# Graph attention layer with gated branches, residual and layer normalisation

A Trainium2 kernel in raw Bass, and a series of changes to it. Each change is traced through the code, then its result is given.

The 2048 rows are handled as 8 chunks of two 128-row blocks; block q is `c * CHUNK_BLOCKS + b`, and buffers such as `den_b`, `den`, `mix` and `y` hold one slot per `b`. The tensor engine transposes the adjacency in groups of four tiles and accumulates three products per block in the six banks of `sums`. The scalar engine copies the transposed groups into `left` (`copy_group`) and applies the Sigmoids (`gate_ab`, `squash`); the vector engine builds the masked operands (`gate`), combines the sums (`from_a`, `from_bc`) and normalises (`statistics`). GpSimd adds the residual and computes the reciprocal root in `finish`, and the sync engine loads adjacency chunks and stores rows. Each engine runs its own stream of prologue and loop, with a tail on all but GpSimd, ordered by semaphores that count up per block or per group, so a threshold such as `q + 1` names one block.

## The reference

~~~python
import numpy as np
import jax
import jax.numpy as jnp
def _softmax(x, axis=-1):
    return jax.nn.softmax(x, axis=axis)
def _gelu(x):
    return jax.nn.gelu(x, approximate=True)
def _silu(x):
    return jax.nn.silu(x)
def _sigmoid(x):
    return jax.nn.sigmoid(x)
def _layernorm(x, axis=-1, eps=1e-05):
    m = jnp.mean(x, axis=axis, keepdims=True)
    v = jnp.var(x, axis=axis, keepdims=True)
    return (x - m) / jnp.sqrt(v + eps)
def _scatter_add(tgt, idx, src, axis=0):
    return tgt.at[idx].add(src)
def _segment_sum(src, seg, n):
    return jax.ops.segment_sum(src, seg, n)
kernel_name = 'mk_adj_resnorm_d1_adj_r2_9131c3'
def setup_inputs(seed: int=0):
    np.random.seed(seed)
    _w = jnp.asarray
    def _rec_inputs():
        import jax
        import jax.numpy as jnp
        _gk = jax.random.key(seed)
        x = -0.0005963 + 1.001 * jax.random.normal(jax.random.fold_in(_gk, 1), (2048, 256), jnp.float32)
        _a = jax.random.bernoulli(jax.random.fold_in(_gk, 2), 0.00390625, (2048, 2048))
        _af = _a.astype(jnp.float32)
        adj = _af
        return (x, adj)
    x, adj = _rec_inputs()
    def _L0_gnn_setup():
        import jax, jax.numpy as jnp
        import numpy as np
        N = 3072
        D_IN = 256
        D_OUT = 256
        DENSITY = 0.005
        key = jax.random.key(seed)
        ks = jax.random.split(key, 12)
        x = jax.random.normal(ks[0], (N, D_IN), dtype=jnp.float32)
        adj_a = (jax.random.uniform(ks[1], (N, N)) < DENSITY).astype(jnp.float32)
        adj_b = (jax.random.uniform(ks[2], (N, N)) < DENSITY).astype(jnp.float32)
        W_sa = jax.random.normal(ks[3], (D_IN, D_OUT), dtype=jnp.float32) * (1.414 / np.sqrt(D_IN + D_OUT))
        a_sa = jax.random.normal(ks[4], (1, 2 * D_OUT), dtype=jnp.float32) * (1.414 / np.sqrt(1 + 2 * D_OUT))
        stdv = 1.0 / np.sqrt(D_OUT)
        W_gcnb = jax.random.uniform(ks[5], (D_IN, D_OUT), minval=-stdv, maxval=stdv, dtype=jnp.float32)
        b_gcnb = jax.random.uniform(ks[6], (D_OUT,), minval=-stdv, maxval=stdv, dtype=jnp.float32)
        s = 1.0 / np.sqrt(2 * D_IN)
        Wa = jax.random.uniform(ks[7], (1, 2 * D_IN), minval=-s, maxval=s, dtype=jnp.float32)
        ba = jax.random.uniform(ks[8], (1,), minval=-s, maxval=s, dtype=jnp.float32)
        Wb = jax.random.uniform(ks[9], (1, 2 * D_IN), minval=-s, maxval=s, dtype=jnp.float32)
        bb = jax.random.uniform(ks[10], (1,), minval=-s, maxval=s, dtype=jnp.float32)
        return {'x': x, 'adj_a': adj_a, 'adj_b': adj_b, 'W_sa': W_sa, 'a_sa': a_sa, 'W_gcnb': W_gcnb, 'b_gcnb': b_gcnb, 'Wa': Wa, 'ba': ba, 'Wb': Wb, 'bb': bb}
    _L0_gnn_all = _L0_gnn_setup()
    _L0_gnn_in = {k: v for k, v in _L0_gnn_all.items() if k in ('W_sa', 'a_sa', 'W_gcnb', 'b_gcnb', 'Wa', 'ba', 'Wb', 'bb')}
    del _L0_gnn_all
    return {'x': x, 'adj': adj, 'L0_gnn_W_sa': _L0_gnn_in['W_sa'], 'L0_gnn_a_sa': _L0_gnn_in['a_sa'], 'L0_gnn_W_gcnb': _L0_gnn_in['W_gcnb'], 'L0_gnn_b_gcnb': _L0_gnn_in['b_gcnb'], 'L0_gnn_Wa': _L0_gnn_in['Wa'], 'L0_gnn_ba': _L0_gnn_in['ba'], 'L0_gnn_Wb': _L0_gnn_in['Wb'], 'L0_gnn_bb': _L0_gnn_in['bb']}
def reference(x, adj, L0_gnn_W_sa, L0_gnn_a_sa, L0_gnn_W_gcnb, L0_gnn_b_gcnb, L0_gnn_Wa, L0_gnn_ba, L0_gnn_Wb, L0_gnn_bb):
    import jax
    import jax.numpy as jnp
    def _L0_gnn_ref(x, adj_a, adj_b, W_sa, a_sa, W_gcnb, b_gcnb, Wa, ba, Wb, bb):
        import jax, jax.numpy as jnp
        import numpy as np
        N = 3072
        D_IN = 256
        D_OUT = 256
        DENSITY = 0.005
        type_sum_a = adj_a @ x
        type_sum_b = adj_b @ x
        attn_a = jax.nn.sigmoid(jnp.concatenate([type_sum_a, x], axis=1) @ Wa.T + ba)
        attn_b = jax.nn.sigmoid(jnp.concatenate([type_sum_b, x], axis=1) @ Wb.T + bb)
        h = x @ W_sa
        Hd = h.shape[1]
        s_left = h @ a_sa[0, :Hd]
        s_right = h @ a_sa[0, Hd:]
        scores = s_left[:, None] + s_right[None, :]
        e = jnp.where(adj_a != 0, jnp.exp(-jax.nn.leaky_relu(scores, 0.01)), 0.0)
        attn = e / (jnp.sum(e, axis=1, keepdims=True) + 1e-05)
        x_a = attn @ h
        x_b = adj_b @ (x @ W_gcnb) + b_gcnb
        return jax.nn.sigmoid(attn_a * x_a + attn_b * x_b)
    x = _layernorm(x + _L0_gnn_ref(x, adj, adj, L0_gnn_W_sa, L0_gnn_a_sa, L0_gnn_W_gcnb, L0_gnn_b_gcnb, L0_gnn_Wa, L0_gnn_ba, L0_gnn_Wb, L0_gnn_bb), axis=-1)
    return x
_drawn_inputs = setup_inputs
def setup_inputs(seed=0):
    import zlib
    import numpy as np
    out = dict(_drawn_inputs(seed))
    spreads = {}
    factors = {'L0_gnn_a_sa': 2.762, 'L0_gnn_b_gcnb': 8.0, 'L0_gnn_Wa': 2.769}
    for name, (base, spread) in spreads.items():
        noise = np.random.default_rng([zlib.crc32(name.encode()), seed]).standard_normal(out[name].shape)
        drawn = base * np.exp(spread * noise) if base else spread * noise
        out[name] = jnp.asarray(drawn.astype(out[name].dtype))
    for name, factor in factors.items():
        out[name] = (out[name] * factor).astype(out[name].dtype)
    return out
~~~

## The kernel

This version passes the check below.

~~~python
from contextlib import ExitStack
import concourse.bass as bass
from concourse import mybir
P = 128
F32 = mybir.dt.float32
BF16 = mybir.dt.bfloat16
FP16 = mybir.dt.float16
I32 = mybir.dt.int32
ALU = mybir.AluOpType
ACT = mybir.ActivationFunctionType
AX_X = mybir.AxisListType.X
SLOPE = 0.01
DEN_EPS = 1e-5
LN_EPS = 1e-5
EXP_ROOM = 80.0
ROW_SIZE = 8192.0
EXPONENT = 0x7F800000
CHUNK_BLOCKS = 2
GROUP = 4
def build(nc, x, adj, w_sa, a_sa, w_gcnb, b_gcnb, wa, ba, wb, bb, out):
    n, d = x.shape
    T = n // P
    KH = d // P
    CI = CHUNK_BLOCKS * P
    CHUNKS = n // CI
    GROUPS = T // GROUP
    RC = d + 4
    MC = d + 2
    FROM_G, FROM_H = 0, 1
    S_LEFT, S_RIGHT = d + 2, d + 3
    LOOP_PAIRS = (CHUNKS - 2) // 2
    MATS = 3
    x_v = x.rearrange("(t p) d -> p t d", p=P)
    adj_v = adj.rearrange("(q p) m -> q p m", p=P)
    out_v = out.rearrange("(q p) d -> q p d", p=P)
    with ExitStack() as ctx:
        def sb(name, shape, dt):
            return ctx.enter_context(nc.sbuf_tensor(name, shape, dt))
        def sem(name):
            return ctx.enter_context(nc.semaphore(name))
        x_sb = sb("x_sb", [P, T, d], F32)
        adj_raw = sb("adj_raw", [P, 2, CHUNK_BLOCKS, n], F32)
        left = sb("left", [P, 2, MATS, T, CI], BF16)
        right = sb("right", [P, MATS, T, 2, MC], FP16)
        s_left_row = sb("s_left_row", [P, n], F32)
        proj = sb("proj", [P, T, 2, RC], F32)
        w_all = sb("w_all", [P, 2, KH, RC], F32)
        b_bc = sb("b_bc", [P, d], F32)
        gate_b = sb("gate_b", [P, 2], F32)
        xT = sb("xT", [P, 2, d], F32)
        ident_f = sb("ident_f", [P, P], F32)
        ident_b = sb("ident_b", [P, P], BF16)
        ones = sb("ones", [P, P], F32)
        w_left = sb("w_left", [P, KH, P], F32)
        w_max = sb("w_max", [P, 2], F32)
        x_max = sb("x_max", [P, T], F32)
        row_bound = sb("row_bound", [P, T], F32)
        row_top = sb("row_top", [P, T], F32)
        row_pow = sb("row_pow", [P, T], F32)
        row_inv = sb("row_inv", [P, T], F32)
        left_c = sb("left_c", [P, T], F32)
        s_clip = sb("s_clip", [P, T, 2], F32)
        s_neg = sb("s_neg", [P, T], F32)
        u_raw = sb("u_raw", [P, 2, T], F32)
        q_raw = sb("q_raw", [P, T], F32)
        p_raw = sb("p_raw", [P, T], F32)
        p_top = sb("p_top", [P, T], BF16)
        p_rec = sb("p_rec", [P, T], F32)
        p_rest = sb("p_rest", [P, T], F32)
        scale = sb("scale", [P, MATS, T], F32)
        uv = sb("uv", [P, T, 2], F32)
        gate_x = sb("gate_x", [P, T, 2], F32)
        z = sb("z", [P, 2, 2], F32)
        attn = sb("attn", [P, 2, 2], F32)
        den_b = sb("den_b", [P, 2, 1], F32)
        den = sb("den", [P, 2, 1], F32)
        rden = sb("rden", [P, 2, 1], F32)
        alpha = sb("alpha", [P, 2, 2], F32)
        xb = sb("xb", [P, 2, d], F32)
        mix = sb("mix", [P, 2, d], F32)
        y = sb("y", [P, 2, d], F32)
        stats = sb("stats", [P, 2, 6], F32)
        mean_var = sb("mean_var", [P, 2, 2], F32)
        var_eps = sb("var_eps", [P, 2, 1], F32)
        minus_half = sb("minus_half", [P, 1], F32)
        rstd = sb("rstd", [P, 2, 1], F32)
        y_out = sb("y_out", [P, 2, d], F32)
        a_bc = y[:, :, :].rearrange("p b d -> p (b d)")
        a_prod = mix[:, 0, :]
        tp_bank = [ctx.enter_context(nc.psum_tensor(f"tp_bank{i}", [P, 512], F32)) for i in range(2)]
        sums = ctx.enter_context(nc.psum_tensor("sums", [P, 2 * MATS, 512], F32))
        acc = [sums[:, i, :] for i in range(2 * MATS)]
        x_bank = tp_bank[0]
        proj_bank = [acc[1], acc[2]]
        first_bank = [acc[4], tp_bank[1]]
        s_bank = acc[5]
        w_loaded = sem("w_loaded")
        w_sa_loaded = sem("w_sa_loaded")
        a_loaded = sem("a_loaded")
        small_loaded = sem("small_loaded")
        x_loaded = [sem(f"x_loaded{g}") for g in range(GROUPS)]
        adj_loaded = [sem(f"adj_loaded{i}") for i in range(2)]
        consts_zeroed = sem("consts_zeroed")
        consts_ready = sem("consts_ready")
        w_left_ready = sem("w_left_ready")
        w_max_part = sem("w_max_part")
        w_max_ready = sem("w_max_ready")
        pad_ready = sem("pad_ready")
        w_vecs_ready = sem("w_vecs_ready")
        xT_in_psum = sem("xT_in_psum")
        xT_ready = sem("xT_ready")
        proj_in_psum = sem("proj_in_psum")
        proj_ready = sem("proj_ready")
        cols = sem("cols")
        clip_ready = sem("clip_ready")
        exps_ready = sem("exps_ready")
        scale_a_ready = sem("scale_a_ready")
        scale_bc_ready = sem("scale_bc_ready")
        u_ready = sem("u_ready")
        high_ready = [sem(f"high_ready{m}") for m in range(MATS)]
        low_ready = [sem(f"low_ready{m}") for m in range(MATS)]
        s_row_in_psum = sem("s_row_in_psum")
        s_row_ready = sem("s_row_ready")
        adjT_in_psum = sem("adjT_in_psum")
        a_ready = sem("a_ready")
        ac_ready = sem("ac_ready")
        b_ready = sem("b_ready")
        c_ready = sem("c_ready")
        a_sums_ready = sem("a_sums_ready")
        sums_ready = sem("sums_ready")
        sums_read = sem("sums_read")
        z_ready = sem("z_ready")
        row0_loaded = sem("row0_loaded")
        attn_ready = sem("attn_ready")
        den_b_ready = sem("den_b_ready")
        den_ready = sem("den_ready")
        rden_ready = sem("rden_ready")
        alpha_ready = sem("alpha_ready")
        xb_gated_ready = sem("xb_gated_ready")
        mix_b_ready = sem("mix_b_ready")
        sig_ready = sem("sig_ready")
        y_ready = sem("y_ready")
        stats_ready = sem("stats_ready")
        mean_var_ready = sem("mean_var_ready")
        var_eps_ready = sem("var_eps_ready")
        rstd_ready = sem("rstd_ready")
        out_ready = sem("out_ready")
        out_stored = [sem(f"out_stored{b}") for b in range(2)]
        def adj_bf16(par, b, t):
            words = adj_raw[:, par, b, :].bitcast(BF16).rearrange("p (m two) -> p m two", two=2)
            return words[:, t * P:(t + 1) * P, 1]
        def group_count(c, g):
            return 2 * g + c + 1 if isinstance(c, int) and c < 2 else c * GROUPS + g + 1
        def gate_count(c, g):
            turns = [(0, 0), (1, 0), (0, 1), (1, 1), (0, 2), (0, 3), (1, 2), (1, 3)]
            return turns.index((c, g)) + 1 if isinstance(c, int) and c < 2 else c * GROUPS + g + 1
        def is_first(c):
            return isinstance(c, int) and c == 0
        def tp_slot(bank, u):
            return bank[:, :].bitcast(BF16)[:, u * CI:(u + 1) * CI]
        block = ctx.enter_context(nc.Block())
        @block.sync
        def _(sp):
            def load_adj(c, par):
                for b in range(CHUNK_BLOCKS):
                    sp.dma_start(adj_raw[:, par, b, :], adj_v[bass.ds(c * CHUNK_BLOCKS + b, 1), :, :]
                                 .rearrange("q p m -> p (q m)")).then_inc(adj_loaded[par], 16)
            def store_chunk(c):
                for b in range(CHUNK_BLOCKS):
                    sp.wait_ge(out_ready, c * CHUNK_BLOCKS + b + 1)
                    sp.dma_start(out_v[bass.ds(c * CHUNK_BLOCKS + b, 1), :, :].rearrange("q p d -> p (q d)"),
                                 y_out[:, b, :]).then_inc(out_stored[b], 16)
            def step(c, par, load):
                if load:
                    sp.wait_ge(adjT_in_psum, (c + 2) * GROUPS)
                    load_adj(c + 3, 1 - par)
                store_chunk(c)
            def load_x(t0, t1, done):
                sp.dma_start(x_sb[:, t0:t1, :], x_v[:, t0:t1, :]).then_inc(done, 16)
            load_x(0, 1, row0_loaded)
            sp.dma_start(w_all[:, FROM_G, :, 0:d], w_gcnb.rearrange("(k p) n -> p k n", p=P)).then_inc(w_loaded, 16)
            sp.dma_start(w_all[:, FROM_H, :, 0:d], w_sa.rearrange("(k p) n -> p k n", p=P)).then_inc(w_sa_loaded, 16)
            sp.dma_start(a_bc, a_sa[0, :].partition_broadcast(P)).then_inc(a_loaded, 16)
            load_x(1, GROUP, x_loaded[0])
            for g in range(1, GROUPS):
                load_x(g * GROUP, (g + 1) * GROUP, x_loaded[g])
            load_adj(0, 0)
            load_adj(1, 1)
            sp.wait_ge(adjT_in_psum, group_count(0, GROUPS - 1))
            load_adj(2, 0)
            with sp.Fori(0, (CHUNKS - 4) // 2) as k:
                for par in range(2):
                    step(2 * k + par, par, True)
            for c in range(CHUNKS - 4, CHUNKS):
                step(c, c % 2, c + 3 < CHUNKS)
            for b in range(CHUNK_BLOCKS):
                sp.wait_ge(out_stored[b], 16 * CHUNKS)
        @block.tensor
        def _(pe):
            pe.wait_ge(consts_ready, 2)
            def transpose_x(t):
                if t == 0:
                    pe.wait_ge(row0_loaded, 16)
                elif t % GROUP == 0 or t == 1:
                    pe.wait_ge(x_loaded[t // GROUP], 16)
                if t:
                    pe.wait_ge(xT_ready, t)
                for k in range(KH):
                    mm = nc.tensor.transpose(x_bank[:, k * P:(k + 1) * P],
                                             x_sb[:, t, k * P:(k + 1) * P], ident_f[:, :])
                mm.then_inc(xT_in_psum, 1)
            def project(t):
                pe.wait_ge(xT_ready, t + 1)
                for part in (FROM_G, FROM_H):
                    if t:
                        pe.wait_ge(proj_ready, 2 * t - 1 + part)
                    for k in range(KH):
                        mm = nc.tensor.matmul(proj_bank[part][:, 0:RC], xT[:, t % 2, k * P:(k + 1) * P],
                                              w_all[:, part, k, :], start=(k == 0), stop=(k == KH - 1))
                    mm.then_inc(proj_in_psum, 1)
            def spread_s_left(t):
                if t % GROUP == 0 and t:
                    pe.wait_ge(s_row_ready, t // GROUP)
                for k in range(KH):
                    mm = nc.tensor.matmul(s_bank[:, (t % GROUP) * P:(t % GROUP + 1) * P], w_left[:, k, :],
                                          xT[:, t % 2, k * P:(k + 1) * P], start=(k == 0), stop=(k == KH - 1))
                mm.then_inc(s_row_in_psum, 1)
            def transpose_group(c, par, rnd, g, bank):
                if g == 0:
                    pe.wait_ge(adj_loaded[par], 16 * CHUNK_BLOCKS * rnd)
                for u in range(GROUP):
                    for b in range(CHUNK_BLOCKS):
                        mm = nc.tensor.transpose(tp_slot(bank, u)[:, b * P:(b + 1) * P],
                                                 adj_bf16(par, b, g * GROUP + u), ident_b[:, :])
                mm.then_inc(adjT_in_psum, 1)
            def products_a(g):
                pe.wait_ge(a_ready, group_count(0, g))
                for t in range(g * GROUP, (g + 1) * GROUP):
                    pe.wait_ge(high_ready[0], t + 1)
                    pe.wait_ge(low_ready[0], t + 1)
                    for b in range(CHUNK_BLOCKS):
                        for half in range(2):
                            mm = nc.tensor.matmul(acc[b * MATS][:, 0:MC], left[:, 0, 0, t, b * P:(b + 1) * P],
                                                  right[:, 0, t, half, :], start=(t == 0 and half == 0),
                                                  stop=(t == T - 1 and half == 1))
                if g == GROUPS - 1:
                    mm.then_inc(a_sums_ready, CHUNK_BLOCKS)
            def first_group(c, g):
                if g:
                    pe.wait_ge(ac_ready, group_count(c, g - 1))
                transpose_group(c, c, 1, g, first_bank[c])
            transpose_x(0)
            pe.wait_ge(w_loaded, 16 * 3)
            pe.wait_ge(pad_ready, 1)
            for t in range(T):
                if t + 1 < T:
                    transpose_x(t + 1)
                if t == 0:
                    pe.wait_ge(w_vecs_ready, 2 * KH)
                project(t)
                if t == 0:
                    pe.wait_ge(w_left_ready, KH)
                spread_s_left(t)
                g = t // GROUP - 1
                if g >= 0 and t % GROUP in (0, 2):
                    first_group(t % GROUP // 2, g)
                if g >= 1 and t % GROUP == 2:
                    products_a(g - 1)
            for c in range(2):
                first_group(c, GROUPS - 1)
            products_a(GROUPS - 2)
            products_a(GROUPS - 1)
            def product(c, par, b, m, first):
                for t in range(T):
                    g = t // GROUP
                    if b == 0 and t % GROUP == 0:
                        pe.wait_ge((a_ready, b_ready, c_ready)[m], (gate_count if m else group_count)(c, g))
                    if first:
                        pe.wait_ge(high_ready[m], t + 1)
                        pe.wait_ge(low_ready[m], t + 1)
                    for half in range(2):
                        mm = nc.tensor.matmul(acc[b * MATS + m][:, 0:MC],
                                              left[:, par, m, t, b * P:(b + 1) * P],
                                              right[:, m, t, half, :],
                                              start=(t == 0 and half == 0), stop=(t == T - 1 and half == 1))
                if m == 0:
                    mm.then_inc(a_sums_ready, 1)
                if m == MATS - 1:
                    mm.then_inc(sums_ready, 1)
            def next_group(k, par, g):
                pe.wait_ge(ac_ready, (2 * k + par + 1) * GROUPS + g - 1)
                transpose_group(2 * k + par + 1, 1 - par, k + par + 1, g, tp_bank[g % 2])
            def step(k, par, nxt):
                c = 2 * k + par
                for b in range(CHUNK_BLOCKS):
                    for m in range(MATS):
                        if nxt and b * MATS + m < GROUPS:
                            next_group(k, par, b * MATS + m)
                        if m == 0:
                            pe.wait_ge(sums_read, c * CHUNK_BLOCKS + b - 1)
                        product(c, par, b, m, False)
            pe.wait_ge(proj_ready, 2 * T)
            pe.wait_ge(s_row_ready, GROUPS)
            for m in (1, 2):
                for b in range(CHUNK_BLOCKS):
                    product(0, 0, b, m, b == 0)
            step(0, 1, True)
            with pe.Fori(1, LOOP_PAIRS) as k:
                for par in range(2):
                    step(k, par, True)
            step(LOOP_PAIRS, 0, True)
            step(LOOP_PAIRS, 1, False)
        @block.scalar
        def _(act):
            for col, row in ((d, wa), (d + 1, wb)):
                act.dma_start(w_all[:, :, :, col:col + 1],
                              row.rearrange("a (s k p) -> p s k a", p=P, k=KH),
                              allow_slow_non_contiguous=True).then_inc(w_loaded, 16)
            act.dma_start(b_bc[:, :], b_gcnb.partition_broadcast(P)).then_inc(small_loaded, 16)
            act.dma_start(gate_b[:, 0:1], ba.partition_broadcast(P)).then_inc(small_loaded, 16)
            act.dma_start(gate_b[:, 1:2], bb.partition_broadcast(P)).then_inc(small_loaded, 16)
            def copy_xT(t):
                act.wait_ge(xT_in_psum, t + 1)
                if t >= 2:
                    act.wait_ge(s_row_in_psum, t - 1)
                nc.scalar.activation(xT[:, t % 2, :], x_bank[:, 0:d], ACT.Copy).then_inc(xT_ready, 1)
            def copy_proj(t):
                for part in (FROM_G, FROM_H):
                    act.wait_ge(proj_in_psum, 2 * t + part + 1)
                    nc.scalar.activation(proj[:, t, part, :], proj_bank[part][:, 0:RC],
                                         ACT.Copy).then_inc(proj_ready, 1)
            def exps(g):
                ts = slice(g * GROUP, (g + 1) * GROUP)
                act.wait_ge(clip_ready, g + 1)
                nc.scalar.activation(p_raw[:, ts], s_clip[:, ts, 1], ACT.Exp, scale=-1.0)
                nc.scalar.activation(p_top[:, ts], s_clip[:, ts, 1], ACT.Exp, scale=-1.0)
                nc.scalar.activation(q_raw[:, ts], proj[:, ts, FROM_H, S_RIGHT], ACT.Exp,
                                     scale=-SLOPE).then_inc(exps_ready, 1)
            def high_a(t):
                act.wait_ge(scale_a_ready, 1)
                nc.scalar.activation(right[:, 0, t, 0, :], proj[:, t, FROM_G, 0:MC], ACT.Copy,
                                     scale=scale[:, 0, t:t + 1]).then_inc(high_ready[0], 1)
            def copy_a(par, t, bank):
                return nc.scalar.activation(left[:, par, 0, t, :], tp_slot(bank, t % GROUP), ACT.Copy,
                                            scale=row_pow[:, t:t + 1])
            def copy_ac(par, t, bank):
                return nc.scalar.activation(left[:, par, 2, t, :], tp_slot(bank, t % GROUP), ACT.Copy,
                                            scale=left_c[:, t:t + 1])
            def copy_first(c, t):
                g = t // GROUP
                act.wait_ge(scale_a_ready, 2)
                act.wait_ge(scale_bc_ready, g + 1)
                act.wait_ge(adjT_in_psum, group_count(c, g))
                a, ac = copy_a(c, t, first_bank[c]), copy_ac(c, t, first_bank[c])
                if t % GROUP == GROUP - 1:
                    a.then_inc(a_ready, 1)
                    ac.then_inc(ac_ready, 1)
            def copy_s_row(g):
                act.wait_ge(s_row_in_psum, (g + 1) * GROUP)
                nc.scalar.activation(s_left_row[:, g * 512:(g + 1) * 512], s_bank, ACT.Copy).then_inc(s_row_ready, 1)
            def after(g, u):
                t0 = g * GROUP
                if u == 0:
                    exps(g)
                high_a(t0 + u)
                first = {0: [(1, t0 - 2), (1, t0 - 1)] if g else [], 1: [(0, t0), (0, t0 + 1)],
                         2: [(0, t0 + 2), (0, t0 + 3)], 3: [(1, t0), (1, t0 + 1)]}
                for c, t in first[u]:
                    copy_first(c, t)
            copy_xT(0)
            for t in range(T):
                if t + 1 < T:
                    copy_xT(t + 1)
                copy_proj(t)
                if t % GROUP == GROUP - 1:
                    copy_s_row(t // GROUP)
                if t >= GROUP:
                    after(t // GROUP - 1, t % GROUP)
            for u in range(GROUP):
                after(GROUPS - 1, u)
            for t in (T - 2, T - 1):
                copy_first(1, t)
            nc.scalar.activation(u_raw[:, 0, :], s_clip[:, :, 0], ACT.Exp, scale=-1.0)
            nc.scalar.activation(u_raw[:, 1, :], proj[:, :, FROM_H, S_LEFT], ACT.Exp, scale=-SLOPE).then_inc(u_ready, 1)
            def copy_group(c, par, g):
                if g == 0:
                    act.wait_ge(sums_ready, (c - 1) * CHUNK_BLOCKS)
                act.wait_ge(adjT_in_psum, c * GROUPS + g + 1)
                for u in range(GROUP):
                    a = copy_a(par, g * GROUP + u, tp_bank[g % 2])
                a.then_inc(a_ready, 1)
                for u in range(GROUP):
                    ac = copy_ac(par, g * GROUP + u, tp_bank[g % 2])
                ac.then_inc(ac_ready, 1)
            def gate_ab(c, b):
                q = c * CHUNK_BLOCKS + b
                act.wait_ge(z_ready, q + 1)
                nc.scalar.activation(attn[:, b, :], z[:, b, :], ACT.Sigmoid).then_inc(attn_ready, 1)
                act.wait_ge(attn_ready, q + 1)
                nc.scalar.activation(xb[:, b, :], xb[:, b, :], ACT.Copy,
                                     scale=attn[:, b, 1:2]).then_inc(xb_gated_ready, 1)
            def squash(c, b):
                q = c * CHUNK_BLOCKS + b
                act.wait_ge(sums_read, q + 1)
                nc.scalar.activation(mix[:, b, :], mix[:, b, :], ACT.Sigmoid).then_inc(sig_ready, 1)
            def step(c, par, nxt):
                if nxt:
                    copy_group(c + 1, 1 - par, 0)
                squash(c - 1, 1)
                if nxt:
                    copy_group(c + 1, 1 - par, 1)
                gate_ab(c, 0)
                if nxt:
                    for g in range(2, GROUPS):
                        copy_group(c + 1, 1 - par, g)
                squash(c, 0)
                gate_ab(c, 1)
            for b in range(CHUNK_BLOCKS):
                gate_ab(0, b)
            squash(0, 0)
            step(1, 1, True)
            with act.Fori(1, LOOP_PAIRS) as k:
                for par in range(2):
                    step(2 * k + par, par, True)
            step(CHUNKS - 2, 0, True)
            step(CHUNKS - 1, 1, False)
            squash(CHUNKS - 1, 1)
        @block.vector
        def _(dve):
            nc.vector.memset(w_all[:, FROM_G, :, d + 2:RC], 0.0).then_inc(pad_ready, 1)
            nc.vector.memset(ones[:, :], 1.0).then_inc(pad_ready, 1)
            dve.wait_ge(a_loaded, 16)
            dve.wait_ge(w_sa_loaded, 16)
            for side in (1, 0):
                for k in range(KH):
                    if k or not side:
                        dve.wait_ge(w_vecs_ready, (1 - side) * KH + k)
                    nc.vector.tensor_tensor_reduce(out=a_prod, in0=w_all[:, FROM_H, k, 0:d],
                                                   in1=a_bc[:, side * d:(side + 1) * d], scale=1.0, scalar=0.0,
                                                   op0=ALU.mult, op1=ALU.add,
                                                   accum_out=w_all[:, FROM_H, k, S_LEFT + side:S_LEFT + side + 1]
                                                   ).then_inc(w_vecs_ready, 1)
            dve.wait_ge(w_vecs_ready, 2 * KH)
            dve.wait_ge(pad_ready, 2)
            for k in range(KH):
                nc.vector.tensor_scalar(w_left[:, k, :], ones[:, :], w_all[:, FROM_H, k, S_LEFT:S_LEFT + 1], None,
                                        ALU.mult).then_inc(w_left_ready, 1)
            dve.wait_ge(w_loaded, 16 * 3)
            nc.vector.tensor_reduce(w_max[:, 0:1], w_all[:, :, :, 0:d + 2].rearrange("p s k c -> p (s k) c"),
                                    mybir.AxisListType.XY, ALU.max, apply_absolute_value=True).then_inc(w_max_part, 1)
            steps = [0]
            def settled(op):
                steps[0] += 1
                op.then_inc(cols, 1)
                dve.wait_ge(cols, steps[0])
            dve.wait_ge(row0_loaded, 16)
            for g in range(GROUPS):
                dve.wait_ge(x_loaded[g], 16)
                op = nc.vector.tensor_reduce(x_max[:, g * GROUP:(g + 1) * GROUP],
                                             x_sb[:, g * GROUP:(g + 1) * GROUP, :], AX_X, ALU.max,
                                             apply_absolute_value=True)
            dve.wait_ge(w_max_ready, 1)
            settled(op)
            settled(nc.vector.tensor_scalar(row_bound[:, :], x_max[:, :], w_max[:, 1:2], float(d), ALU.mult, ALU.mult))
            settled(nc.vector.tensor_scalar(row_top[:, :], row_bound[:, :], 1.0, None, ALU.max))
            settled(nc.vector.tensor_scalar(row_inv[:, :].bitcast(I32), row_top[:, :].bitcast(I32),
                                            EXPONENT, EXPONENT, ALU.bitwise_and, ALU.bitwise_xor))
            nc.vector.tensor_scalar(scale[:, 0, :], row_inv[:, :], ROW_SIZE / 2, None,
                                    ALU.mult).then_inc(scale_a_ready, 1)
            nc.vector.tensor_scalar(row_pow[:, :].bitcast(I32), row_top[:, :].bitcast(I32), EXPONENT, None,
                                    ALU.bitwise_and).then_inc(scale_a_ready, 1)
            def scores(g):
                t0, t1 = g * GROUP, (g + 1) * GROUP
                dve.wait_ge(proj_ready, 2 * t1)
                nc.vector.tensor_scalar(s_clip[:, t0:t1, :], proj[:, t0:t1, FROM_H, S_LEFT:S_RIGHT + 1],
                                        -EXP_ROOM, EXP_ROOM, ALU.max, ALU.min).then_inc(clip_ready, 1)
                nc.vector.tensor_scalar(s_neg[:, t0:t1], proj[:, t0:t1, FROM_H, S_RIGHT], -1.0, None, ALU.mult)
            def scales(g):
                t0, t1 = g * GROUP, (g + 1) * GROUP
                dve.wait_ge(scale_a_ready, 2)
                dve.wait_ge(exps_ready, g + 1)
                settled(nc.vector.reciprocal(p_rec[:, t0:t1], p_top[:, t0:t1]))
                settled(nc.vector.tensor_tensor(p_rest[:, t0:t1], p_raw[:, t0:t1], p_rec[:, t0:t1], ALU.mult))
                nc.vector.tensor_tensor(left_c[:, t0:t1], row_pow[:, t0:t1], p_top[:, t0:t1], ALU.mult)
                nc.vector.tensor_tensor(scale[:, 1, t0:t1], q_raw[:, t0:t1], scale[:, 0, t0:t1], ALU.mult)
                nc.vector.tensor_tensor(scale[:, 2, t0:t1], p_rest[:, t0:t1], scale[:, 0, t0:t1],
                                        ALU.mult).then_inc(scale_bc_ready, 1)
                dve.wait_ge(scale_bc_ready, g + 1)
                settled(nc.vector.tensor_copy(right[:, 1:3, t0:t1, 0, d], scale[:, 1:3, t0:t1]))
                nc.vector.tensor_tensor(right[:, 1:3, t0:t1, 1, d], scale[:, 1:3, t0:t1],
                                        right[:, 1:3, t0:t1, 0, d], ALU.subtract)
            def low(m, t):
                part, width = (FROM_G, MC) if m == 0 else (FROM_H, d)
                dve.wait_ge(high_ready[m], t + 1)
                nc.vector.scalar_tensor_tensor(out=right[:, m, t, 1, 0:width], in0=proj[:, t, part, 0:width],
                                               scalar=scale[:, m, t:t + 1], in1=right[:, m, t, 0, 0:width],
                                               op0=ALU.mult, op1=ALU.subtract).then_inc(low_ready[m], 1)
            def gate(m, c, par, g):
                if not (isinstance(c, int) and c < 2) and g == 0:
                    dve.wait_ge(sums_ready, (c - 1) * CHUNK_BLOCKS)
                dve.wait_ge(a_ready if m == 1 else ac_ready, group_count(c, g))
                s_row = s_left_row[:, bass.ds(c * CI, CI)]
                for u in range(GROUP):
                    t = g * GROUP + u
                    op = nc.vector.scalar_tensor_tensor(out=left[:, par, m, t, :], in0=s_row,
                                                        scalar=s_neg[:, t:t + 1],
                                                        in1=left[:, par, 0 if m == 1 else 2, t, :],
                                                        op0=ALU.is_lt if m == 1 else ALU.is_ge, op1=ALU.mult)
                op.then_inc(b_ready if m == 1 else c_ready, 1)
            def from_a(c, b):
                q = c * CHUNK_BLOCKS + b
                acc_a = acc[b * MATS]
                dve.wait_ge(a_sums_ready, q + 1)
                gate_q = gate_x[:, bass.ds(q, 1), :].rearrange("p q s -> p (q s)")
                nc.vector.scalar_tensor_tensor(out=z[:, b, :], in0=acc_a[:, d:d + 2], scalar=1.0 / ROW_SIZE,
                                               in1=gate_q, op0=ALU.mult, op1=ALU.add)
                nc.vector.scalar_tensor_tensor(out=xb[:, b, :], in0=acc_a[:, 0:d], scalar=1.0 / ROW_SIZE,
                                               in1=b_bc[:, :], op0=ALU.mult, op1=ALU.add).then_inc(z_ready, 1)
            def from_bc(c, b):
                q = c * CHUNK_BLOCKS + b
                acc_b, acc_c = acc[b * MATS + 1], acc[b * MATS + 2]
                dve.wait_ge(sums_ready, q + 1)
                uv_q = uv[:, bass.ds(q, 1), :].rearrange("p q s -> p (q s)")
                nc.vector.tensor_scalar(den_b[:, b, :], acc_b[:, d:d + 1], uv_q[:, 1:2], DEN_EPS,
                                        ALU.mult, ALU.add).then_inc(den_b_ready, 1)
                dve.wait_ge(den_b_ready, q + 1)
                nc.vector.scalar_tensor_tensor(out=den[:, b, :], in0=acc_c[:, d:d + 1], scalar=uv_q[:, 0:1],
                                               in1=den_b[:, b, :], op0=ALU.mult, op1=ALU.add).then_inc(den_ready, 1)
                dve.wait_ge(den_ready, q + 1)
                nc.vector.reciprocal(rden[:, b, :], den[:, b, :]).then_inc(rden_ready, 1)
                dve.wait_ge(rden_ready, q + 1)
                dve.wait_ge(attn_ready, q + 1)
                nc.vector.tensor_scalar(alpha[:, b, :], uv_q, rden[:, b, :], attn[:, b, 0:1], ALU.mult,
                                        ALU.mult).then_inc(alpha_ready, 1)
                dve.wait_ge(alpha_ready, q + 1)
                dve.wait_ge(xb_gated_ready, q + 1)
                nc.vector.scalar_tensor_tensor(out=mix[:, b, :], in0=acc_b[:, 0:d], scalar=alpha[:, b, 1:2],
                                               in1=xb[:, b, :], op0=ALU.mult,
                                               op1=ALU.add).then_inc(mix_b_ready, 1)
                dve.wait_ge(mix_b_ready, q + 1)
                nc.vector.scalar_tensor_tensor(out=mix[:, b, :], in0=acc_c[:, 0:d], scalar=alpha[:, b, 0:1],
                                               in1=mix[:, b, :], op0=ALU.mult, op1=ALU.add).then_inc(sums_read, 1)
            def statistics(c, b):
                q = c * CHUNK_BLOCKS + b
                dve.wait_ge(y_ready, q + 1)
                nc.vector.bn_stats(stats[:, b, :], y[:, b, :]).then_inc(stats_ready, 1)
                if b > 0 or not is_first(c):
                    normalise(c, 0) if b else normalise(c - 1, 1)
                else:
                    dve.wait_ge(stats_ready, q + 1)
                nc.vector.bn_aggr(mean_var[:, b, :], stats[:, b, :]).then_inc(mean_var_ready, 1)
                dve.wait_ge(mean_var_ready, q + 1)
                nc.vector.tensor_scalar(var_eps[:, b, :], mean_var[:, b, 1:2], LN_EPS, None,
                                        ALU.add).then_inc(var_eps_ready, 1)
            def normalise(c, b, more=True):
                q = c * CHUNK_BLOCKS + b
                if more:
                    dve.wait_ge(stats_ready, q + 2)
                dve.wait_ge(rstd_ready, q + 1)
                if not is_first(c):
                    dve.wait_ge(out_stored[b], 16 * c)
                nc.vector.tensor_scalar(y_out[:, b, :], y[:, b, :], mean_var[:, b, 0:1], rstd[:, b, :],
                                        ALU.subtract, ALU.mult).then_inc(out_ready, 1)
            def step(c, par, nxt):
                def gates(g):
                    if nxt:
                        gate(1, c + 1, 1 - par, g)
                        gate(2, c + 1, 1 - par, g)
                from_bc(c - 1, 1)
                gates(0)
                from_a(c, 0)
                statistics(c - 1, 1)
                gates(1)
                gates(2)
                from_bc(c, 0)
                gates(3)
                from_a(c, 1)
                statistics(c, 0)
            def lows(m, g):
                for t in range(g * GROUP, (g + 1) * GROUP):
                    low(m, t)
            nc.vector.memset(right[:, 1:3, :, :, d + 1:d + 2], 0.0)
            scores(0)
            scales(0)
            for g in range(1, GROUPS - 1):
                scores(g)
                lows(0, g - 1)
                scales(g)
                lows(1, g - 1)
                lows(2, g - 1)
                if g == 1:
                    dve.wait_ge(s_row_ready, 1)
                for c in range(2):
                    gate(1, c, c, g - 1)
                    gate(2, c, c, g - 1)
            scores(GROUPS - 1)
            lows(0, GROUPS - 2)
            scales(GROUPS - 1)
            lows(0, GROUPS - 1)
            for m in (1, 2):
                for g in (GROUPS - 2, GROUPS - 1):
                    lows(m, g)
                    gate(m, 0, 0, g)
            dve.wait_ge(u_ready, 1)
            dve.wait_ge(small_loaded, 16 * 3)
            nc.vector.tensor_scalar(uv[:, :, :], u_raw[:, :, :].rearrange("p s t -> p t s"), 1.0 / ROW_SIZE, None,
                                    ALU.mult).then_inc(cols, 1)
            for s in range(2):
                nc.vector.tensor_scalar(gate_x[:, :, s:s + 1], proj[:, :, FROM_H, d + s:d + s + 1],
                                        gate_b[:, s:s + 1], None, ALU.add).then_inc(cols, 1)
            dve.wait_ge(cols, steps[0] + 3)
            dve.wait_ge(s_row_ready, GROUPS)
            from_a(0, 0)
            from_a(0, 1)
            for m in (1, 2):
                for g in (GROUPS - 2, GROUPS - 1):
                    gate(m, 1, 1, g)
            from_bc(0, 0)
            statistics(0, 0)
            step(1, 1, True)
            with dve.Fori(1, LOOP_PAIRS) as k:
                for par in range(2):
                    step(2 * k + par, par, True)
            step(CHUNKS - 2, 0, True)
            step(CHUNKS - 1, 1, False)
            from_bc(CHUNKS - 1, 1)
            statistics(CHUNKS - 1, 1)
            normalise(CHUNKS - 1, 1, more=False)
        @block.gpsimd
        def _(pool):
            nc.gpsimd.memset(ident_f[:, :], 0.0).then_inc(consts_zeroed, 1)
            nc.gpsimd.memset(ident_b[:, :], 0.0).then_inc(consts_zeroed, 1)
            nc.gpsimd.memset(minus_half[:, :], -0.5)
            pool.wait_ge(consts_zeroed, 2)
            for m in (ident_f, ident_b):
                nc.gpsimd.affine_select(out=m[:, :], in_=m[:, :], compare_op=ALU.not_equal, fill=1.0, base=0,
                                        pattern=[[-1, P]], channel_multiplier=1).then_inc(consts_ready, 1)
            def high(m, t):
                nc.gpsimd.tensor_tensor(right[:, m, t, 0, 0:d], proj[:, t, FROM_H, 0:d],
                                        scale[:, m, t:t + 1].to_broadcast([P, d]), ALU.mult).then_inc(high_ready[m], 1)
            pool.wait_ge(w_max_part, 1)
            nc.gpsimd.partition_all_reduce(w_max[:, 1:2], w_max[:, 0:1], P, bass.bass_isa.ReduceOp.max
                                           ).then_inc(w_max_ready, 1)
            for g in range(GROUPS):
                pool.wait_ge(scale_bc_ready, g + 1)
                for m in (1, 2):
                    for t in range(g * GROUP, (g + 1) * GROUP):
                        high(m, t)
            def finish(c, b, recycled):
                q = c * CHUNK_BLOCKS + b
                pool.wait_ge(sig_ready, q + 1)
                if recycled:
                    pool.wait_ge(out_ready, q - 1)
                nc.gpsimd.tensor_tensor(y[:, b, :], x_sb[:, bass.ds(q, 1), :].rearrange("p q d -> p (q d)"),
                                        mix[:, b, :], ALU.add).then_inc(y_ready, 1)
                pool.wait_ge(var_eps_ready, q + 1)
                nc.gpsimd.tensor_tensor(rstd[:, b, :], var_eps[:, b, :], minus_half[:, :],
                                        ALU.pow).then_inc(rstd_ready, 1)
            for b in range(CHUNK_BLOCKS):
                finish(0, b, False)
            with pool.Fori(1, CHUNKS) as c:
                for b in range(CHUNK_BLOCKS):
                    finish(c, b, True)
_INS = ["x", "adj", "L0_gnn_W_sa", "L0_gnn_a_sa", "L0_gnn_W_gcnb", "L0_gnn_b_gcnb",
        "L0_gnn_Wa", "L0_gnn_ba", "L0_gnn_Wb", "L0_gnn_bb"]
def kernel(**inputs):
    import numpy as _np
    import concourse.bacc as _bacc
    from concourse import mybir as _mybir
    from concourse.bass_utils import run_bass_kernel_spmd as _run
    nc = _bacc.Bacc("TRN2", target_bir_lowering=False, num_devices=1)
    arrays, args = {}, []
    for name in _INS:
        a = _np.ascontiguousarray(inputs[name])
        arrays[f"in_{name}_dram"] = a
        args.append(nc.dram_tensor(f"in_{name}_dram", a.shape, _mybir.dt.from_np(a.dtype), kind="ExternalInput").ap())
    o = nc.dram_tensor("out_dram", tuple(inputs["x"].shape), _mybir.dt.float32, kind="ExternalOutput").ap()
    build(nc, *args, o)
    r = _run(nc, [arrays], core_ids=[0])
    return r.results[0]["out_dram"]
~~~

## The check

Each version is built for the chip and then run in the instruction-level simulator with its race detector on. The run must end, and the outputs must be finite and agree with the reference within bounds. A version can fail by a data race (a PSUM bank conflict among them), a semaphore race, a deadlock, NaN or inf, wrong values, a read of memory that it has not written, or a refusal by the build. The simulator fills memory that was never written with NaN and refuses most reads of bytes that still belong to an earlier tile.

## Change 1, to the kernel above

~~~diff
--- before.py
+++ after.py
@@ -415,16 +415,17 @@
                         copy_group(c + 1, 1 - par, g)
                 squash(c, 0)
                 gate_ab(c, 1)
+                squash(c, 1)
             for b in range(CHUNK_BLOCKS):
                 gate_ab(0, b)
-            squash(0, 0)
+            for b in range(CHUNK_BLOCKS):
+                squash(0, b)
             step(1, 1, True)
             with act.Fori(1, LOOP_PAIRS) as k:
                 for par in range(2):
                     step(2 * k + par, par, True)
             step(CHUNKS - 2, 0, True)
             step(CHUNKS - 1, 1, False)
-            squash(CHUNKS - 1, 1)
         @block.vector
         def _(dve):
             nc.vector.memset(w_all[:, FROM_G, :, d + 2:RC], 0.0).then_inc(pad_ready, 1)
@@ -566,16 +567,16 @@
                     if nxt:
                         gate(1, c + 1, 1 - par, g)
                         gate(2, c + 1, 1 - par, g)
-                from_bc(c - 1, 1)
                 gates(0)
+                statistics(c - 1, 1)
                 from_a(c, 0)
-                statistics(c - 1, 1)
                 gates(1)
                 gates(2)
                 from_bc(c, 0)
                 gates(3)
+                statistics(c, 0)
                 from_a(c, 1)
-                statistics(c, 0)
+                from_bc(c, 1)
             def lows(m, g):
                 for t in range(g * GROUP, (g + 1) * GROUP):
                     low(m, t)
@@ -617,13 +618,13 @@
                     gate(m, 1, 1, g)
             from_bc(0, 0)
             statistics(0, 0)
+            from_bc(0, 1)
             step(1, 1, True)
             with dve.Fori(1, LOOP_PAIRS) as k:
                 for par in range(2):
                     step(2 * k + par, par, True)
             step(CHUNKS - 2, 0, True)
             step(CHUNKS - 1, 1, False)
-            from_bc(CHUNKS - 1, 1)
             statistics(CHUNKS - 1, 1)
             normalise(CHUNKS - 1, 1, more=False)
         @block.gpsimd
~~~

The change places `from_bc(c, 1)` and a `squash(c, 1)` at the end of each chunk's own step, reorders the `statistics` and `from_a` calls around them, and removes their trailing calls after the last step. Two things are to be checked: whether the DVE's new order leaves every wait in `statistics` and `from_bc` satisfiable, and whether each block of `mix` gets one Sigmoid and one `sig_ready` increment.

On the vector engine `from_bc(0, 1)` now closes the prologue and `from_bc(c, 1)` closes `step`, so `sums_read` stands at 2c when `statistics(c - 1, 1)` is reached. Its `y_ready` wait for 2c comes through `finish` from `squash(c - 1, 1)`, which needs just that count. `from_bc(c, 1)` needs `attn_ready` at 2c + 2, and `from_a(c, 1)` one line above supplies the `z_ready` for it. These waits can be met.

The scalar prologue runs `squash(0, 0)` and `squash(0, 1)`, and `sig_ready` reaches 2. `step(1, 1, True)` then runs `copy_group(2, 0, 0)` and the line `squash(c - 1, 1)`, which is still there and with c = 1 is `squash(0, 1)` again. Its wait, `sums_read` at 2, was met by `from_bc(0, 1)`, before the first Sigmoid. The copies wait for `adjT_in_psum` 9, whose transpose needed `ac_ready` 7, older than both calls.

The second Sigmoid therefore reads `mix[:, 1, :]` unordered against the first one's write, a data race. The value is wrong as well: Sigmoid is applied twice, and `sig_ready` counts three for two blocks.

Verdict: it fails with a data race.

Result: the version failed with a data race.

~~~text
RaceCondition: Single-core race (core 0)
READ(mix) without proper synchronization with prior op WRITE(mix) which is Activation instruction #157, but this READ is only synchronized with Activation instructions through #156.
Prior Instruction I-2336 : ACT Activation wait:S[sums_read]>=2 out=[dt.float32@mix_set+256:[[512, 128], [1, 256]]] in=[dt.float32@mix_set+256:[[512, 128], [1, 256]], 0, 1, 0] func=ActivationFunctionType.Sigmoid  update:S[sig_ready]++1
Current Instruction I-2348 : ACT Activation wait:S[sums_read]>=2 out=[dt.float32@mix_set+256:[[512, 128], [1, 256]]] in=[dt.float32@mix_set+256:[[512, 128], [1, 256]], 0, 1, 0] func=ActivationFunctionType.Sigmoid  update:S[sig_ready]++1
~~~

## Change 2, to the kernel above

~~~diff
--- before.py
+++ after.py
@@ -406,25 +406,23 @@
             def step(c, par, nxt):
                 if nxt:
                     copy_group(c + 1, 1 - par, 0)
-                squash(c - 1, 1)
-                if nxt:
-                    copy_group(c + 1, 1 - par, 1)
                 gate_ab(c, 0)
                 if nxt:
-                    for g in range(2, GROUPS):
+                    for g in range(1, GROUPS):
                         copy_group(c + 1, 1 - par, g)
                 squash(c, 0)
                 gate_ab(c, 1)
+                squash(c, 1)
             for b in range(CHUNK_BLOCKS):
                 gate_ab(0, b)
-            squash(0, 0)
+            for b in range(CHUNK_BLOCKS):
+                squash(0, b)
             step(1, 1, True)
             with act.Fori(1, LOOP_PAIRS) as k:
                 for par in range(2):
                     step(2 * k + par, par, True)
             step(CHUNKS - 2, 0, True)
             step(CHUNKS - 1, 1, False)
-            squash(CHUNKS - 1, 1)
         @block.vector
         def _(dve):
             nc.vector.memset(w_all[:, FROM_G, :, d + 2:RC], 0.0).then_inc(pad_ready, 1)
@@ -521,12 +519,14 @@
                 acc_b, acc_c = acc[b * MATS + 1], acc[b * MATS + 2]
                 dve.wait_ge(sums_ready, q + 1)
                 uv_q = uv[:, bass.ds(q, 1), :].rearrange("p q s -> p (q s)")
-                nc.vector.tensor_scalar(den_b[:, b, :], acc_b[:, d:d + 1], uv_q[:, 1:2], DEN_EPS,
-                                        ALU.mult, ALU.add).then_inc(den_b_ready, 1)
+                nc.vector.tensor_tensor(den_b[:, b, :], acc_b[:, d:d + 1], uv_q[:, 1:2],
+                                        ALU.mult).then_inc(den_b_ready, 1)
                 dve.wait_ge(den_b_ready, q + 1)
                 nc.vector.scalar_tensor_tensor(out=den[:, b, :], in0=acc_c[:, d:d + 1], scalar=uv_q[:, 0:1],
                                                in1=den_b[:, b, :], op0=ALU.mult, op1=ALU.add).then_inc(den_ready, 1)
-                dve.wait_ge(den_ready, q + 1)
+                dve.wait_ge(den_ready, 2 * q + 1)
+                nc.vector.tensor_scalar(den[:, b, :], den[:, b, :], DEN_EPS, None, ALU.add).then_inc(den_ready, 1)
+                dve.wait_ge(den_ready, 2 * q + 2)
                 nc.vector.reciprocal(rden[:, b, :], den[:, b, :]).then_inc(rden_ready, 1)
                 dve.wait_ge(rden_ready, q + 1)
                 dve.wait_ge(attn_ready, q + 1)
@@ -566,16 +566,16 @@
                     if nxt:
                         gate(1, c + 1, 1 - par, g)
                         gate(2, c + 1, 1 - par, g)
-                from_bc(c - 1, 1)
                 gates(0)
+                statistics(c - 1, 1)
                 from_a(c, 0)
-                statistics(c - 1, 1)
                 gates(1)
                 gates(2)
                 from_bc(c, 0)
                 gates(3)
+                statistics(c, 0)
                 from_a(c, 1)
-                statistics(c, 0)
+                from_bc(c, 1)
             def lows(m, g):
                 for t in range(g * GROUP, (g + 1) * GROUP):
                     low(m, t)
@@ -617,13 +617,13 @@
                     gate(m, 1, 1, g)
             from_bc(0, 0)
             statistics(0, 0)
+            from_bc(0, 1)
             step(1, 1, True)
             with dve.Fori(1, LOOP_PAIRS) as k:
                 for par in range(2):
                     step(2 * k + par, par, True)
             step(CHUNKS - 2, 0, True)
             step(CHUNKS - 1, 1, False)
-            from_bc(CHUNKS - 1, 1)
             statistics(CHUNKS - 1, 1)
             normalise(CHUNKS - 1, 1, more=False)
         @block.gpsimd
~~~

The change moves `from_bc(c, 1)` and `squash(c, 1)` into chunk `c`'s own step, reorders the calls around them, and adds `DEN_EPS` in a separate in-place instruction on `den`. Two things are to be checked: whether the waits among `squash`, `copy_group`, `from_bc` and the products can all be met in the new order, and whether the `den_ready` thresholds match two increments per block.

The scalar `step` copies group 0 of chunk c + 1 and then waits in `gate_ab(c, 0)` for `z_ready` 2c + 1. The vector engine reaches `from_a(c, 0)` after `gates(0)`, served by group 0, and `statistics(c - 1, 1)`, whose `y_ready` 2c follows from `squash(c - 1, 1)` in the preceding scalar step, or in the prologue for c = 1. The product behind it needs `sums_read` 2c - 1. The fourth transpose, waiting for `ac_ready` 4(c + 1) + 2, stands after all three products of block 0, so group 1 can be copied after the gate. `from_bc(c, 0)` then frees `squash(c, 0)`, that frees `statistics(c, 0)`, and `from_a(c, 1)`, `gate_ab(c, 1)`, `from_bc(c, 1)`, `squash(c, 1)` follow one another. The prologue calls cover blocks 0 and 1, and each step covers 2c and 2c + 1 once.

`den_ready` stands at 2q when block q starts. The `scalar_tensor_tensor` makes it 2q + 1, on which the in-place add waits; the add makes it 2q + 2, on which `reciprocal` waits. `den_b` no longer includes `DEN_EPS`, so 1e-5 enters once, as in the reference.

Verdict: it passes the check.

Result: the version passed the check.

## Change 3, to the kernel above

~~~diff
--- before.py
+++ after.py
@@ -526,7 +526,9 @@
                 dve.wait_ge(den_b_ready, q + 1)
                 nc.vector.scalar_tensor_tensor(out=den[:, b, :], in0=acc_c[:, d:d + 1], scalar=uv_q[:, 0:1],
                                                in1=den_b[:, b, :], op0=ALU.mult, op1=ALU.add).then_inc(den_ready, 1)
-                dve.wait_ge(den_ready, q + 1)
+                dve.wait_ge(den_ready, 2 * q + 1)
+                nc.vector.tensor_scalar(den[:, b, :], den[:, b, :], DEN_EPS, None, ALU.add).then_inc(den_ready, 1)
+                dve.wait_ge(den_ready, 2 * q + 2)
                 nc.vector.reciprocal(rden[:, b, :], den[:, b, :]).then_inc(rden_ready, 1)
                 dve.wait_ge(rden_ready, q + 1)
                 dve.wait_ge(attn_ready, q + 1)
~~~

The change inserts an in-place add of `DEN_EPS` to `den` before the reciprocal, which increments `den_ready` again, and rewrites the waits on that semaphore. Two things are to be checked: whether the waits at `2 * q + 1` and `2 * q + 2` order both writes of `den` before their readers for every block, and whether the total epsilon in `den` keeps the output within bounds.

`from_bc` runs once per block: `from_bc(0, 0)` in the prologue, `from_bc(c - 1, 1)` and `from_bc(c, 0)` in each step, `from_bc(CHUNKS - 1, 1)` at the tail. Each call adds two to `den_ready`, so block q starts at 2q. The `scalar_tensor_tensor` makes 2q + 1 and the add waits for exactly that; the add makes 2q + 2 and `reciprocal` waits for it. The Trainium skill's page "VectorE: DVE Perf Modes" names a semaphore as one remedy for a stale read between such dependent instructions, and both pairs have one. The wait on `rden_ready` ends the reads of `den` before the slot is rewritten.

`den_b` already holds `DEN_EPS`, so the denominator is the sum plus 2e-5 against 1e-5. `x_a` shrinks by 1e-5 / (sum + 2e-5). One edge with a non-positive score contributes at least 1, which makes that at most 1e-5. A 1% shift needs a sum under 1e-3, every score in the row above 6.9, against a spread near 3.9 and eight edges on average. Such a shift passes a Sigmoid of slope at most 1/4, which leaves about 0.0025 for `x_a` near 1.

Verdict: it passes the check.

Result: the version passed the check.

## Change 4, on top of change 2

~~~diff
--- before.py
+++ after.py
@@ -519,8 +519,8 @@
                 acc_b, acc_c = acc[b * MATS + 1], acc[b * MATS + 2]
                 dve.wait_ge(sums_ready, q + 1)
                 uv_q = uv[:, bass.ds(q, 1), :].rearrange("p q s -> p (q s)")
-                nc.vector.tensor_tensor(den_b[:, b, :], acc_b[:, d:d + 1], uv_q[:, 1:2],
-                                        ALU.mult).then_inc(den_b_ready, 1)
+                nc.vector.tensor_scalar(den_b[:, b, :], acc_b[:, d:d + 1], uv_q[:, 1:2], DEN_EPS,
+                                        ALU.mult, ALU.add).then_inc(den_b_ready, 1)
                 dve.wait_ge(den_b_ready, q + 1)
                 nc.vector.scalar_tensor_tensor(out=den[:, b, :], in0=acc_c[:, d:d + 1], scalar=uv_q[:, 0:1],
                                                in1=den_b[:, b, :], op0=ALU.mult, op1=ALU.add).then_inc(den_ready, 1)
~~~

The change computes `den_b` with a `tensor_scalar` that multiplies by `uv_q[:, 1:2]` and adds `DEN_EPS`, in place of a `tensor_tensor` multiply, and leaves the later add on `den` standing. Two things are to be checked: whether the denominator reaching `reciprocal` agrees with the reference within bounds, and whether `den_b_ready` and `den_ready` still count as their waits expect.

`den_b` becomes `acc_b[:, d:d + 1]` times `uv_q[:, 1:2]` plus 1e-5, `den` adds `acc_c[:, d:d + 1]` times `uv_q[:, 0:1]`, and the later in-place add brings another 1e-5. The reciprocal sees the edge sum S plus 2e-5, and the reference divides by S plus 1e-5. With S at 1, which one edge of non-positive score already reaches, the ratio differs by 1e-5; with S at 1e-2 by 1e-3; a 1% shift needs S under 1e-3, with every score in the row above 6.9, against a spread near 3.9 and eight edges on average. A row without edges has zero numerators, so its `x_a` stays 0. What remains goes through a gate of at most 1 and a Sigmoid of slope at most 1/4 before being added to `x`, so the output stays close.

The new `tensor_scalar` raises `den_b_ready` once, like the `tensor_tensor` it replaces, and has one PSUM tensor input. In the version it starts from, `from_bc` runs for blocks 0 and 1 in the prologue and for 2c and 2c + 1 in steps 1 to 7: 16 calls. `den_b_ready` is therefore `q + 1` only after block q's own write. `den_ready` moves from 2q to 2q + 1 and 2q + 2, the two thresholds waited for.

Verdict: it passes the check.

Result: the version passed the check.
